# A change to a kernel

A Trainium2 kernel in raw Bass for eight cores. Each change is traced through the code before it is run; then its result is given, and at the end why.

## The inputs

From the reference program:

~~~python
kernel_name = 'mk_macaron_d1_jaxref_r4_f9b17d'
~~~

The reference program's inputs, by name, type and shape, before any split over the cores:

~~~text
L0_attn_x: float32 [4, 512, 512]
L0_attn_Wq: float32 [2048, 512]
L0_attn_Wk: float32 [2048, 512]
L0_attn_Wv: float32 [2048, 512]
L0_attn_Wa: float32 [2048, 512]
L0_attn_ba: float32 [2048]
L0_attn_Wb: float32 [16, 512]
L0_attn_bb: float32 [16]
L0_attn_qconv_w: float32 [2048, 4]
L0_attn_qconv_b: float32 [2048]
L0_attn_kconv_w: float32 [2048, 4]
L0_attn_kconv_b: float32 [2048]
L0_attn_vconv_w: float32 [2048, 4]
L0_attn_vconv_b: float32 [2048]
L0_attn_Wg: float32 [2048, 512]
L0_attn_Wo: float32 [512, 2048]
L0_attn_ln_w: float32 [128]
L0_attn_ln_b: float32 [128]
L0_ffn_lut: float32 [16]
L0_ffn_gate_idx: int32 [1376, 512]
L0_ffn_up_idx: int32 [1376, 512]
L0_ffn_down_idx: int32 [512, 1376]
~~~

## The kernel

This version passes the check below. Parts that the changes do not touch are left out, as marked.

~~~python
from contextlib import ExitStack
import concourse.bass as bass
from concourse import mybir
F32 = mybir.dt.float32
F32R = mybir.dt.float32r
BF16 = mybir.dt.bfloat16
I32 = mybir.dt.int32
U8 = mybir.dt.uint8
U16 = mybir.dt.uint16
ALU = mybir.AluOpType
ACT = mybir.ActivationFunctionType
CORES = 8
P = 128
B, T, HID = 4, 512, 512
H, D, K = 16, 128, 4
N = H
INTER, LUT = 1376, 16
KH = HID // P
OT = (INTER + P - 1) // P
OLAST = INTER - (OT - 1) * P
TT = T // P
EPS = 1e-5
TL = T * B // CORES
TO = TL // P
SUP, BLK = 32, 8
# ... lines 26 to 30 left out
GU_AT = [2 * KH * P * o for o in range(OT)]
# ... lines 32 to 38 left out
def after(eng, sem, n):
    if n > 0:
        eng.wait_ge(sem, n)
# ... lines 42 to 53 left out
def identity_step(pool, ident, sem):
    pool.memset(ident[:, :], 0.0).then_inc(sem, 1)
    pool.wait_ge(sem, 1)
    pool.affine_select(out=ident[:, :], in_=ident[:, :], compare_op=ALU.not_equal, fill=1.0, base=0,
                       pattern=[[-1, P]], channel_multiplier=1).then_inc(sem, 1)
def row_stats(dve, x, n, st, mv, ve, stats):
# ... lines 60 to 65 left out
    dve.tensor_scalar(ve[:, :], mv[:, :, 1], EPS, None, ALU.add).then_inc(stats, 1)
# ... lines 67 to 74 left out
def quantised_ffn(nc, xt, ident, x, lut, idx_d, gu_d, wd_d, W, w, w_in):
    with ExitStack() as ctx:
# ... lines 77 to 94 left out
        half = s_.sb("half", [P, TT])
# ... lines 96 to 170 left out
        def _(pool):
            identity_step(pool, ident, consts_done)
            pool.memset(half[:, :], -0.5).then_inc(consts_done, 1)
# ... lines 174 to 177 left out
            pool.tensor_tensor(rstd[:, :], ve[:, :], half[:, :], ALU.pow).then_inc(rstd_done, 1)
        @block.tensor
        def _(pe):
            pe.wait_ge(consts_done, 2)
            pe.wait_ge(xn_done, TT)
            for k in range(KH):
                for t in range(TT):
                    last = pe.transpose(po[k][:, t * P:(t + 1) * P], xn[:, t, k * P:(k + 1) * P], ident[:, :])
                last.then_inc(tp_done, 1)
            pe.wait_ge(tp_free, KH)
            for o in range(OT):
                m = rows(o)
                pe.wait_ge(look, STEP * (o + 1))
                for mat, (bank, sem) in enumerate(((pg, gate_done), (pu, up_done))):
                    after(pe, sil_done if mat == 0 else h_done, o)
                    for k in range(KH):
                        last = pe.matmul(bank[0:m, :], weight(o, mat, k), xnT[:, k, :], start=(k == 0), stop=(k == KH - 1))
                    last.then_inc(sem, 1)
            for p in range(OT, PIECES):
                pe.wait_ge(look, STEP * (p + 1))
                first = 2 * (p - OT)
                pe.wait_ge(h_done, min(first + 2, OT))
                for t in range(TT):
                    for a in range(first, min(first + 2, OT)):
                        m = rows(a)
                        last = pe.matmul(po[t][:, :], hT[0:m, a, t * P:(t + 1) * P],
                                         lev[p % 2][0:m, 0, (a - first) * HID:(a - first + 1) * HID],
# ... lines 205 to 207 left out
        def _(act):
# ... lines 209 to 244 left out
            for p in range(PIECES):
# ... lines 246 to 251 left out
                if p == 0:
                    for k in range(KH):
                        act.wait_ge(tp_done, k + 1)
                        act.activation(xnT[:, k, :], po[k][:, :], ACT.Copy).then_inc(tp_free, 1)
# ... lines 256 to 259 left out
        def _(dve):
# ... lines 261 to 312 left out
            for t in range(TT):
                dve.wait_ge(o_done, TT * (WP - 1) + t + 1)
                dve.scalar_tensor_tensor(xt[:, t, :], po[t][:, :], 0.5, xt[:, t, :], ALU.mult, ALU.add).then_inc(y_done, 1)
MATS = "kvqag"
BACK = K // 2 * 2
def projections(nc, xt, ident, w, w_in, x1, live, k_d, v_d, a_d, q_d, g_d, b_d, gk_d, gq_d, W, cw_d, ba, Wb, bb):
    with ExitStack() as ctx:
# ... lines 320 to 338 left out
        FT, QT, BT = T // P, TL // P, P // BLK
        same = s_.sb("same", [P, BT, BLK])
# ... lines 341 to 348 left out
        half = s_.sb("half", [P, TT])
# ... lines 350 to 379 left out
        def _(sp):
# ... lines 381 to 390 left out
            for i in range(H // HC):
                hs = slice(i * HC, (i + 1) * HC)
# ... lines 393 to 411 left out
        def _(pool):
            pool.memset(half[:, :], -0.5).then_inc(consts_done, 1)
            pool.wait_ge(consts_done, 1)
            pool.wait_ge(stats, 2 * TT + 1)
            pool.tensor_tensor(rstd[:, :], ve[:, :], half[:, :], ALU.pow).then_inc(rstd_done, 1)
# ... lines 417 to 430 left out
        def _(pe):
            pe.wait_ge(xn_done, TT)
            for k in range(KH):
                after(pe, tp_free, k - 1)
                for t in range(TT):
                    last = pe.transpose(tp[k % 2][:, t * P:(t + 1) * P], xn[:, t, k * P:(k + 1) * P], ident[:, :])
# ... lines 437 to 442 left out
            def gram(h):
# ... lines 444 to 447 left out
                for f in range(FT):
# ... lines 449 to 451 left out
                    else:
                        both = kqh.rearrange("p (i c) t -> p i c t", c=QSUP)[:, 1:3, 4 * (f - QT):4 * (f - QT) + 4, :]
                        bank = tp[0][:, QT * P:] if f == FT - QT else tp[1][:, 0:QT * P]
                        last = pe.matmul(bank, own, both, start=True, stop=True)
# ... lines 456 to 458 left out
            for n, (h, m) in enumerate(UNITS):
# ... lines 460 to 472 left out
                if n == 0:
                    pe.wait_ge(b_done, 2)
                    for f in range(FT):
                        last = pe.transpose(tp[1][:, f * N:(f + 1) * N], be[:, 1, f * P:(f + 1) * P], ident[0:H, 0:H])
# ... lines 477 to 483 left out
        def _(act):
# ... lines 485 to 487 left out
            def split_w(n):
# ... lines 489 to 491 left out
                act.activation(wh[h % 2][:, i, :, :], w[h % 2][:, i, :, :], ACT.Copy).then_inc(wh_done, 1)
            for n in range(M):
                split_w(n)
            for k in range(KH):
                act.wait_ge(tp_done, k + 1)
                act.activation(xh[:, k, :], tp[k % 2][:, :], ACT.Copy).then_inc(xh_done, 1)
                act.activation(xnT[:, k, :], tp[k % 2][:, :], ACT.Copy).then_inc(tp_free, 1)
# ... lines 499 to 504 left out
            for n, (h, m) in enumerate(UNITS):
# ... lines 506 to 526 left out
                if m == "a":
                    act.wait_ge(silu_done, conv_no(M * h) + 1)
                    after(act, gram_mm, h - 1)
                    act.activation(kc[h % 2][:, :].rearrange("p (c t) -> p c t", t=SUP), res_of(h, "k"), ACT.Copy).then_inc(kc_done, 1)
                if n == 0:
                    act.wait_ge(nbT_mm, 1)
                    act.activation(nbT[:, :, :].rearrange("p f n -> p (f n)"), tp[1][:, 0:FT * N], ACT.Copy).then_inc(nbT_done, 1)
# ... lines 534 to 536 left out
        def _(dve):
# ... lines 538 to 548 left out
            dve.tensor_scalar(be[:, 1, :], be[:, 0, :], -1.0 / D, None, ALU.mult).then_inc(b_done, 1)
# ... lines 550 to 561 left out
            def blocks_of(h):
                dve.wait_ge(gram_cut, 2 * h + 2)
                for out, chunks in ((gk[:, 0:FT - QT + 1, h, :], gm[:, 0:FT - QT + 1, :]), (gk[:, FT - 1:, h, :], gm[:, FT:FT + 1, :]),
                                    (gq[:, :, h, :], gm[:, FT - 1::QT, :])):
                    ins = dve.tensor_reduce(out, chunks.rearrange("p f (b t) -> p f t b", t=BLK), mybir.AxisListType.X, ALU.add)
                ins.then_inc(gram_done, 1)
            for n, (h, m) in enumerate(UNITS):
                if m not in "kvq":
                    if m == "a":
                        silu(n - 1)
                    elif h:
# ... lines 573 to 580 left out
                for j in range(1, K):
                    if j > 1:
                        dve.wait_ge(taps, (K - 2) * c + j - 1)
                    ins = dve.scalar_tensor_tensor(yt[:, j:wdt], p[:, 0:wdt - j], cw[:, h, i, K - 1 - j:K - j], yt[:, j:wdt],
                                                   ALU.mult, ALU.add)
# ... lines 586 to 593 left out
def scan(nc, k_d, v_d, a_d, q_d, b_d, gk_d, gq_d, o, al_d):
    with ExitStack() as ctx:
        s_ = Space(nc, ctx, "sc")
        GR = 2
        HG = N // GR
        HEADS = [slice(g * HG, (g + 1) * HG) for g in range(GR)]
        TILE = P // SUP
        TG = HG // TILE
        CB = HG * BLK
        two = lambda name, shape: [s_.sb(f"{name}{u}", shape) for u in range(2)]
# ... lines 604 to 611 left out
        HB = BLK // 2
# ... lines 613 to 621 left out
        W = two("W", [P, NB - 1, HG, BLK])
        WF = two("WF", [P, HG, SUP])
        wS = two("wS", [CB, D])
        wF = two("wF", [P, TG, D])
        X = [s_.sb(f"X{g}", [CB, NB - 1, 2, HG * (SUP - BLK)]) for g in range(GR)]
        kx = s_.sb("kx", [P, NB, N, BLK])
        XF = [s_.sb(f"XF{g}", [P, TG, 2, TILE * SUP]) for g in range(GR)]
        kS = two("kS", [P, GR * TG, D])
        S = two("S", [P, HG, D])
        aT = s_.sb("aT", [N, D])
        Ab = s_.sb("Ab", [P, N, D])
        ident = s_.sb("ident", [P, P])
        busy = s_.sb("busy", [P, 512], BF16)
        mask = s_.sb("mask", [CB, HG])
        mask_t = s_.sb("mask_t", [P, TILE])
        pU = s_.ps("pU")
        pZ = s_.ps("pZ", GR)
        pC = s_.ps("pC", GR)
        pX = s_.ps("pX")
        pT = s_.ps("pT")
        pW = s_.ps("pW")
        sem, sems = s_.sem, s_.sems
        consts, cleared = sem("consts"), sem("cleared")
        CONSTS, CLEARED = 8, 13
        in_done, v_in, gq_in = sems("in_done", 2), sems("v_in", 2), sems("gq_in", 2)
        g_in = sem("g_in")
        kb_done, r_done, dp_step, de_done = (sem(x) for x in ("kb_done", "r_done", "dp_step", "de_done"))
        f_done, n_step = sem("f_done"), sem("n_step")
        x_mm, x_out, kx_done = (sem(x) for x in ("x_mm", "x_out", "kx_done"))
        t_mm, t_out, al_st, al_ld = (sem(x) for x in ("t_mm", "t_out", "al_st", "al_ld"))
        dq_done = sem("dq_done")
        z_mm, w_mm, w_out, c_mm, u_mm = (sems(x, GR) for x in ("z_mm", "w_mm", "w_out", "c_mm", "u_mm"))
        chain, w_done, wf_done, zf, z_add = (sems(x, GR) for x in ("chain", "w_done", "wf_done", "zf", "z_add"))
        r_out = sems("r_out", GR)
        s_dec, s_sum, os_done = (sems(x, GR) for x in ("s_dec", "s_sum", "os_done"))
        om_done, o_step = sem("om_done"), sem("o_step")
        block = ctx.enter_context(nc.Block())
        def is_q(c):
            return c >= QSUP
        def nq(c):
            return max(0, c - QSUP)
        def loads(c):
            return 16 * sum(4 if is_q(i) else 3 for i in range(c % 2, c + 1, 2))
        def blocks(ap):
            return ap.rearrange("p n (j t) -> p j n t", j=NB)
        CH = 9
        CHAIN = NB * CH
# ... lines 669 to 675 stand in the diff
        kt_no = lambda c, g: g if c == 0 else al_no(c - 1) + 1 + g
        wf_no = lambda c, g: al_no(c) + 1 + GR + g
        def x_no(c, p):
            return p if c == 0 else XS + XALL * (c - 1) + p + min(p // 2, GR)
        def xf_no(c, g):
            return x_no(c + 1, 2 * g + 1) + 1
        def pc(g, c, j):
            c, rem = (c, SUP - (j + 1) * BLK) if j < NB - 1 else (c + 1, SUP)
            w = (1 + is_q(c)) * HG * rem
            return pC[g][:, 0:w].rearrange("p (i n t) -> p i n t", i=1 + is_q(c), n=HG)
        def incoming(g, c, j):
# ... lines 687 to 700 stand in the diff
        def keys(eng, c):
            u = c % 2
            eng.wait_ge(in_done[u], loads(c))
            if c >= 2:
                eng.wait_ge(x_mm, x_no(c - 2, XS - 1) + 1)
                if c >= 3:
                    eng.wait_ge(x_mm, xf_no(c - 3, GR - 1) + 1)
                for g in range(GR):
                    after(eng, z_mm[g], c - 2)
            eng.tensor_tensor(kbq[u][:, 0, :, :], k[u][:, :, :], b[u][:, 1, :, :], ALU.mult).then_inc(kb_done, 1)
        @block.sync
        def _(sp):
            def load(c):
                u = c % 2
                if c >= 2:
                    sp.wait_ge(kb_done, c - 1)
                    sp.wait_ge(dp_step, DP * (c - 1))
                    sp.wait_ge(r_done, c - 1)
                    sp.wait_ge(kx_done, c - 1)
                    sp.wait_ge(x_mm, xf_no(c - 2, GR - 1) + 1)
                    sp.wait_ge(t_mm, kt_no(c - 2, GR - 1) + 1)
                    if is_q(c - 2):
                        for g in range(GR):
                            sp.wait_ge(z_mm[g], c - 1)
                for dst, src in ((k, k_d), (a, a_d)):
                    sp.dma_start(dst[u][:, :, :], src[:, c]).then_inc(in_done[u], 16)
                sp.dma_start(b[u][:, :, :, :], b_d[c:c + 1].broadcast_to([P, 2, N, SUP])).then_inc(in_done[u], 16)
                if is_q(c):
                    sp.dma_start(kbq[u][:, 1, :, :], q_d[:, c - QSUP]).then_inc(in_done[u], 16)
            def load_grams(c):
                after(sp, f_done, c)
                after(sp, n_step, 12 * (c - 1) + 6)
                for j in range(NB):
                    src = gk_d[c:c + 1, j, 1:].rearrange("c t n s -> c t (n s)").broadcast_to([P, BLK - 1, N * BLK])
                    sp.dma_start(Gr[:, :, j, :, :].rearrange("p t n s -> p t (n s)"), src).then_inc(g_in, 16)
            def load_values(c):
                u = c % 2
                if c >= 2:
                    for g in range(GR):
                        sp.wait_ge(chain[g], CHAIN * (c - 1))
                    after(sp, om_done, BLK * nq(c - 1))
                sp.dma_start(r[u][:, :, :], v_d[:, c]).then_inc(v_in[u], 16)
            def load_queries(c):
                u = c % 2
                after(sp, o_step, BLK * nq(c - 1))
                sp.dma_start(Gq[u][:, :, :, :, :], gq_d[c - QSUP:c - QSUP + 1].broadcast_to([P, NB, BLK, N, BLK])).then_inc(gq_in[u], 16)
# ... lines 747 to 749 left out
            for c in range(NSUP):
                if c < LAST:
                    load(c + 1)
                if c < LAST - 1:
# ... lines 754 to 756 left out
                    for g in range(GR):
                        after(sp, s_dec[g], c)
                    sp.dma_start(Ab[:, :, :], al_d[c:c + 1].broadcast_to([P, N, D])).then_inc(al_ld, 16)
                if c < LAST:
# ... lines 761 to 765 left out
        def _(pool):
            identity_step(pool, ident, consts)
# ... lines 768 to 776 left out
            pool.affine_select(out=mask_t[:, :], in_=mask_t[:, :], compare_op=ALU.is_ge, fill=0.0, base=0,
                               pattern=[[-SUP, TILE]], channel_multiplier=1).then_inc(consts, 1)
            pool.wait_ge(consts, 7)
            pool.affine_select(out=mask_t[:, :], in_=mask_t[:, :], compare_op=ALU.is_ge, fill=0.0, base=SUP - 1,
                               pattern=[[SUP, TILE]], channel_multiplier=-1).then_inc(consts, 1)
            pool.wait_ge(consts, CONSTS)
            pool.wait_ge(cleared, CLEARED)
            def decays(c):
                u = c % 2
                if c >= 2:
                    for g in range(GR):
# ... lines 788 to 810 left out
            def solve_rows(c):
                u = c % 2
                pool.wait_ge(g_in, 16 * NB * (c + 1))
                pool.wait_ge(dp_step, DP * (c + 1))
                if c >= 2:
                    for g in range(GR):
                        pool.wait_ge(chain[g], CHAIN * (c - 1))
                n = 12 * c
                dec = Dp[:, :, :, :, :].rearrange("p j n s t -> p (j n) s t")
                gram = Gr[:, :, :, :, :].rearrange("p t j n s -> p t (j n) s")
                for h in range(2):
                    kn = KN[u][:, h, :, :, :, :].rearrange("p j n t s -> p (j n) t s")
                    for t in range(1, HB):
                        at = HB * h + t
                        pool.tensor_tensor(kn[:, :, t, 0:t], gram[:, at - 1, :, HB * h:at], dec[:, :, HB * h:at, at], ALU.mult).then_inc(n_step, 1)
                pool.tensor_tensor(KF[u][:, :, :, :, :].rearrange("p j n t s -> p (j n) t s"),
                                   gram[:, HB - 1:, :, 0:HB].rearrange("p t n s -> p n t s"),
                                   dec[:, :, 0:HB, HB:BLK].rearrange("p n s t -> p n t s"), ALU.mult).then_inc(f_done, 1)
                f = KN[u][:, :, :, :, :, :].rearrange("p h j n t s -> p (h j n) (t s)")
                pool.wait_ge(n_step, n + 6)
                pool.tensor_tensor(pq[:, :, 0:2], f[:, :, 9:15:5], f[:, :, 4:10:5], ALU.mult).then_inc(n_step, 1)
                pool.tensor_tensor(pq[:, :, 2:3], f[:, :, 14:15], f[:, :, 8:9], ALU.mult).then_inc(n_step, 1)
                pool.wait_ge(n_step, n + 8)
                pool.tensor_tensor(f[:, :, 8:14:5], f[:, :, 8:14:5], pq[:, :, 0:2], ALU.add).then_inc(n_step, 1)
                pool.tensor_tensor(f[:, :, 12:13], f[:, :, 12:13], pq[:, :, 2:3], ALU.add).then_inc(n_step, 1)
                pool.wait_ge(n_step, n + 10)
                pool.tensor_tensor(pq[:, :, 2:3], f[:, :, 13:14], f[:, :, 4:5], ALU.mult).then_inc(n_step, 1)
                pool.wait_ge(n_step, n + 11)
                pool.tensor_tensor(f[:, :, 12:13], f[:, :, 12:13], pq[:, :, 2:3], ALU.add).then_inc(n_step, 1)
            def q_pairs(c):
                u = c % 2
                pool.wait_ge(gq_in[u], 16 * (nq(c) // 2 + 1))
                for s in range(BLK):
                    f = Gq[u][:, :, s, :, s:]
                    pool.tensor_tensor(f, f, Dp[:, :, :, s, s + 1:], ALU.mult).then_inc(dq_done, 1)
            def o_mult(c):
                u = c % 2
                pool.wait_ge(dq_done, BLK * nq(c + 1))
                for lo, hi in ((0, NB),) if c < LAST else ((0, NB - 1), (NB - 1, NB)):
                    for g in range(GR):
                        pool.wait_ge(r_out[g], NB * nq(c) + hi)
                    for s in range(BLK):
                        f = Gq[u][:, lo:hi, s, :, s:]
                        e = blocks(r[u][:, :, :])[:, lo:hi, :, s:s + 1]
                        ins = pool.tensor_tensor(f, f, e.broadcast_to([P, hi - lo, N, BLK - s]), ALU.mult)
                        if hi == NB:
                            ins.then_inc(om_done, 1)
# ... lines 858 to 864 stand in the diff
            pool.wait_ge(kb_done, 1)
            keys(pool, 1)
            for c in range(NSUP):
                if c and is_q(c - 1):
                    o_mult(c - 1)
                if c < LAST:
                    decays(c + 1)
                    solve_rows(c + 1)
                if c < LAST - 1:
                    state_decay(c, 0)
                    state_decay(c, 1)
                if c < LAST and is_q(c + 1):
                    q_pairs(c + 1)
                if c + 2 < NSUP:
                    keys(pool, c + 2)
            o_mult(LAST)
        @block.tensor
        def _(pe):
            def turn(no, srcs):
                after(pe, t_out, no)
                for i, src in enumerate(srcs):
                    rows_ = src.shape[1]
                    last = pe.transpose(pT[0:rows_, i * D:(i + 1) * D], src, ident[:, :])
                last.then_inc(t_mm, 1)
            def tiles(t, first):
                return [t[:, first + TILE * i:first + TILE * (i + 1), :].rearrange("p n t -> p (n t)") for i in range(TG)]
            def k_tiles(c, g):
                pe.wait_ge(in_done[c % 2], loads(c))
                turn(kt_no(c, g), tiles(k[c % 2], g * HG))
            def decay_rows(c):
                pe.wait_ge(dp_step, DP * (c + 1))
                turn(al_no(c), [suf[c % 2][:, 0, :]])
            def cross(c, j, g):
                u, rem = c % 2, SUP - (j + 1) * BLK
                if j == 0 and g == 0:
                    pe.wait_ge(kx_done, c + 1)
                    pe.wait_ge(kb_done, c + 1)
                    pe.wait_ge(in_done[u], loads(c))
                after(pe, x_out, x_no(c, GR * j + g))
                for i in range(1 + is_q(c)):
                    last = pe.matmul(pX[0:CB, i * HG * rem:(i + 1) * HG * rem], kx[:, j, HEADS[g], :].rearrange("p n t -> p (n t)"),
                                     kbq[u][:, i, HEADS[g], (j + 1) * BLK:], start=True, stop=True)
                last.then_inc(x_mm, 1)
            def cross_super(c, g):
                Q = 1 + is_q(c + 1)
                after(pe, x_out, xf_no(c, g))
                for t in range(TG):
                    hs = slice(g * HG + t * TILE, g * HG + (t + 1) * TILE)
                    for i in range(Q):
                        at = (t * Q + i) * P
                        last = pe.matmul(pX[:, at:at + P], k[c % 2][:, hs, :].rearrange("p n t -> p (n t)"),
                                         kbq[(c + 1) % 2][:, i, hs, :], start=True, stop=True)
                last.then_inc(x_mm, 1)
            def z_start(c, g):
# ... lines 919 to 925 stand in the diff
                    last = pe.matmul(zbank(g)[:, 0:1 + is_q(c), n, :], S[g][:, n, :],
                                     kbq[u][:, 0:1 + is_q(c), g * HG + n, :], start=True, stop=True)
                last.then_inc(z_mm[g], 1)
            def turn_w(c, g, j):
                n = NB * c + j
                pe.wait_ge(w_done[g], (NB - 1) * c + j + 1)
                pe.wait_ge(zf[g], n + 1)
                if is_q(c):
                    pe.wait_ge(os_done[g], NB * nq(c) + j + 1)
                    pe.wait_ge(r_out[g], NB * nq(c) + j + 1)
                pe.transpose(pC[g][0:CB, 0:D], W[g][:, j, :, :].rearrange("p n t -> p (n t)"), ident[:, :]).then_inc(w_mm[g], 1)
            def correct(c, g, j):
                pe.wait_ge(x_out, x_no(c, GR * j + g) + 1)
                pe.wait_ge(w_out[g], (NB - 1) * c + j + 1)
                w = (1 + is_q(c)) * HG * (SUP - (j + 1) * BLK)
                pe.matmul(pC[g][:, 0:w], wS[g][:, :], X[g][:, j, :, :].rearrange("p i x -> p (i x)")[:, 0:w],
                          start=True, stop=True).then_inc(c_mm[g], 1)
            def correct_super(c, g):
                Q = 1 + is_q(c + 1)
                pe.wait_ge(wf_done[g], WFS * (c + 1))
                turn(wf_no(c, g), tiles(WF[g], 0))
                if is_q(c):
                    pe.wait_ge(os_done[g], NB * nq(c + 1))
                    pe.wait_ge(r_out[g], NB * nq(c + 1))
                pe.wait_ge(x_out, xf_no(c, g) + 1)
                pe.wait_ge(t_out, wf_no(c, g) + 1)
                for t in range(TG):
                    last = pe.matmul(pc(g, c, NB - 1)[:, :, t * TILE:(t + 1) * TILE, :], wF[g][:, t, :], XF[g][:, t, 0:Q, :],
# ... lines 954 to 973 stand in the diff
                    pe.matmul(pW[:, :], busy[:, 0:P], busy[:, :], start=True, stop=True)
            pe.wait_ge(consts, CONSTS)
            pe.wait_ge(cleared, CLEARED)
            stay_busy(FILL_START)
            for g in range(GR):
                k_tiles(0, g)
            for p in range(XS):
                cross(0, p // GR, p % GR)
                stay_busy(FILL_CROSS)
            for c in range(NSUP):
                more = c < LAST
                for p in range(XALL if more else XS):
                    j, g = p // GR, p % GR
                    if j < NB - 1:
                        turn_w(c, g, j)
                    else:
                        correct_super(c, g)
                    if j < NB - 1 and more:
                        cross(c + 1, j, g)
                    if j < NB - 1:
                        correct(c, g, j)
                    if p == 0 and more:
                        decay_rows(c)
                    for u in updates(c, p):
                        update(*u)
                    if more and p in (3, 5):
                        z_start(c + 1, p // 4)
                    if more and p in (4, 5):
                        k_tiles(c + 1, p - 4)
                    if more and p in (1, 3):
                        cross_super(c, p // 2)
                    stay_busy((FILLQ if is_q(c) else FILLS)[p])
        @block.scalar
        def _(act):
            def ends(c):
                u = c % 2
                act.wait_ge(dp_step, DP * c + BLK)
                for g in range(GR):
                    after(act, wf_done[g], WFS * (c - 1))
                act.activation(DE[u][:, :, :, :], Dp[:, :, :, :, BLK], ACT.Copy).then_inc(de_done, 1)
            def turn(no, dst, n=TG, lanes=P):
                act.wait_ge(t_mm, no + 1)
                act.activation(dst, pT[0:lanes, 0:n * D], ACT.Copy).then_inc(t_out, 1)
            def copy_k(c, g):
                after(act, u_mm[g], ROWS * (c - 1))
                turn(kt_no(c, g), kS[c % 2][:, g * TG:(g + 1) * TG, :].rearrange("p t d -> p (t d)"))
            def copy_decays(c):
                after(act, al_st, 16 * c)
                turn(al_no(c), aT[:, :], 1, N)
            def order_k(c):
                act.wait_ge(in_done[c % 2], loads(c))
                if c:
                    act.wait_ge(x_mm, x_no(c - 1, XS - 1) + 1)
                act.activation(kx[:, :, :, :], blocks(k[c % 2][:, :, :]), ACT.Copy).then_inc(kx_done, 1)
            def masked(dst, src, mask_, ins_of):
                for n in range(mask_.shape[1]):
                    ins = act.activation(dst[..., n, :], src[..., n, :], ACT.Copy, scale=mask_[:, n:n + 1])
                ins.then_inc(ins_of, 1)
            def x_mask(c, j, g):
                Q, rem = 1 + is_q(c), SUP - (j + 1) * BLK
                w = Q * HG * rem
                act.wait_ge(x_mm, x_no(c, GR * j + g) + 1)
                after(act, c_mm[g], NB * (c - 1) + j + 1)
                split = lambda ap: ap.rearrange("p (i n t) -> p i n t", i=Q, n=HG)
                masked(split(X[g][:, j, :, :].rearrange("p i x -> p (i x)")[:, 0:w]), split(pX[0:CB, 0:w]), mask, x_out)
            def xf_mask(c, g):
                Q = 1 + is_q(c + 1)
                act.wait_ge(x_mm, xf_no(c, g) + 1)
# ... lines 1042 to 1050 stand in the diff
            for g in range(GR):
                copy_k(0, g)
            ends(0)
            for p in range(XS):
                x_mask(0, p // GR, p % GR)
            for c in range(NSUP):
                more = c < LAST
                if more:
                    order_k(c + 1)
                for p in range(XALL if more else XS):
                    j, g = p // GR, p % GR
                    if j < NB - 1:
                        act.wait_ge(w_mm[g], (NB - 1) * c + j + 1)
                        after(act, c_mm[g], NB * c + j)
                        act.activation(wS[g][:, :], pC[g][0:CB, 0:D], ACT.Copy).then_inc(w_out[g], 1)
                    else:
                        after(act, u_mm[g], ROWS * c)
                        turn(wf_no(c, g), wF[g][:, :, :].rearrange("p t d -> p (t d)"))
                    if j < NB - 1 and more:
# ... lines 1070 to 1077 stand in the diff
                        xf_mask(c, p // 2)
                    if more and p == XS:
                        ends(c + 1)
        @block.vector
        def _(dve):
            def at(c, j):
                return CHAIN * c + CH * j
            def begin(c, g, j):
                u, n, Q = c % 2, at(c, j), is_q(c)
                rb, rp = r[u][:, HEADS[g], j * BLK:(j + 1) * BLK], solved(g, c, j)
                if j == 0 and g == 0:
                    dve.wait_ge(dp_step, DP * (c + 1))
                    dve.wait_ge(r_done, c + 1)
                src, zc = z0[:, :, :], incoming(g, c, j)
                if c or j:
                    m = NB * c + j
                    dve.wait_ge(c_mm[g], m)
                    dve.wait_ge(zf[g], m)
                    dve.tensor_tensor(zc, zt[g][:, 0:1 + Q, :, j * BLK:], zc, ALU.add).then_inc(z_add[g], 1)
                    dve.wait_ge(z_add[g], m)
                    src = rp
                after(dve, chain[g], n)
                dve.tensor_tensor(rp, src, D0[u][:, j, HEADS[g], 0:BLK], ALU.mult).then_inc(chain[g], 1)
                dve.wait_ge(chain[g], n + 1)
                dve.tensor_tensor(rp, rb, rp, ALU.add).then_inc(chain[g], 1)
                if Q:
                    dve.tensor_tensor(o[:, nq(c), HEADS[g], j * BLK:(j + 1) * BLK], zc[:, 1, :, 0:BLK], D0[u][:, j, HEADS[g], 1:],
                                      ALU.mult).then_inc(os_done[g], 1)
            def mult(c, g, j, i):
                u, n = c % 2, at(c, j) + 2 + (0, 2, 5)[i]
                f = KF[u][:, j, HEADS[g]] if i == 1 else KN[u][:, i // 2, j, HEADS[g]]
                x = solved(g, c, j)[:, :, HB * (i // 2):HB * (i // 2) + HB]
                if j == 0 and i == 0:
                    dve.wait_ge(f_done, c + 1)
                    dve.wait_ge(n_step, 12 * (c + 1))
                dve.wait_ge(chain[g], n)
                dve.tensor_tensor(tmp[g][:, :, :, :], f, mid(x, 2, HB), ALU.mult).then_inc(chain[g], 1)
            def total(c, g, j, i):
                n = at(c, j) + 3 + (0, 2, 5)[i]
                x = solved(g, c, j)
                dst = (x[:, :, 0:HB], red[g][:, :, :], x[:, :, HB:])[i]
                dve.wait_ge(chain[g], n)
                dve.tensor_reduce(dst, tmp[g][:, :, :, :], mybir.AxisListType.X, ALU.add).then_inc(chain[g], 1)
            def lower(c, g, j):
                x = solved(g, c, j)[:, :, HB:]
                dve.wait_ge(chain[g], at(c, j) + 6)
                dve.tensor_tensor(x, red[g][:, :, :], x, ALU.add).then_inc(chain[g], 1)
            def finish(c, g, j):
                u = c % 2
                src, dec = solved(g, c, j), DE[u][:, j, HEADS[g], :]
                if j == 0:
                    dve.wait_ge(de_done, c + 1)
                dve.wait_ge(chain[g], at(c, j + 1))
                if is_q(c):
                    dve.tensor_copy(r[u][:, HEADS[g], j * BLK:(j + 1) * BLK], src).then_inc(r_out[g], 1)
                if j == NB - 1 and c == LAST:
                    return
                if j < NB - 1:
                    after(dve, w_mm[g], (NB - 1) * (c - 1) + j + 1)
                    after(dve, wf_done[g], WFS * c)
                    dve.tensor_tensor(W[g][:, j, :, :], dec, src, ALU.mult).then_inc(w_done[g], 1)
                else:
                    dve.tensor_tensor(WF[g][:, :, j * BLK:], dec, src, ALU.mult).then_inc(wf_done[g], 1)
            def carry(c, g, j):
                Q = is_q(c)
                rem = SUP - (j + 1) * BLK
                A = mid(mid(D0[c % 2][:, j, HEADS[g], BLK], 2, rem), 1, 1 + Q)
                zn = zt[g][:, 0:1 + Q, :, (j + 1) * BLK:]
                if c or j:
                    dve.tensor_tensor(zn, A, incoming(g, c, j)[:, :, :, BLK:], ALU.mult).then_inc(zf[g], 1)
                else:
                    dve.memset(zn, 0.0).then_inc(zf[g], 1)
            def carry_super(c, g):
                Q = is_q(c + 1)
                A = mid(mid(suf[c % 2][:, 0, HEADS[g]], 2, SUP), 1, 1 + Q)
                dve.wait_ge(z_mm[g], c + 1)
                dve.wait_ge(z_add[g], NB * c + NB - 1)
                dve.tensor_tensor(zt[g][:, 0:1 + Q, :, :], zbank(g)[:, 0:1 + Q], A, ALU.mult).then_inc(zf[g], 1)
            def to_end(c, g):
                dve.wait_ge(w_done[g], (NB - 1) * (c + 1))
                after(dve, t_mm, wf_no(c - 1, g) + 1 if c else 0)
                dst = WF[g][:, :, 0:SUP - BLK].rearrange("p n (j s) -> p j n s", s=BLK)
                dve.tensor_tensor(dst, W[g][:, :, :, :], mid(suf[c % 2][:, 1:NB, HEADS[g]], 3, BLK), ALU.mult).then_inc(wf_done[g], 1)
            def o_add(c, s):
                u = c % 2
                ov = blocks(o[:, nq(c), :, :])[:, :, :, s:]
                if s == 0:
                    for g in range(GR):
                        dve.wait_ge(os_done[g], NB * nq(c + 1))
# ... lines 1167 to 1172 stand in the diff
            for u in range(2):
                dve.memset(KN[u][:, :, :, :, :, :], 0.0).then_inc(cleared, 1)
                dve.memset(D0[u][:, :, :, 0:1], 1.0).then_inc(cleared, 1)
                dve.memset(suf[u][:, :, :], 1.0).then_inc(cleared, 1)
                dve.memset(S[u][:, :, :], 0.0).then_inc(cleared, 1)
            dve.wait_ge(cleared, CLEARED - 2)
            for u in range(2):
                dve.memset(KN[u][:, :, :, :, :, :].rearrange("p h j n t s -> p (h j n) (t s)")[:, :, ::HB + 1], 1.0).then_inc(cleared, 1)
            dve.wait_ge(cleared, CLEARED)
            keys(dve, 0)
            def spare(c):
                w = {}
                def put(cond, key, fn, *args):
# ... lines 1186 to 1191 stand in the diff
                put(more, (3, "second", 2), carry_super, c, 1)
                for i in range(BLK):
                    put(c > 0 and is_q(c - 1), (1 + i // 4, "second", 1 + i % 4), o_add, c - 1, i)
                return w
            for c in range(NSUP):
                more = c < LAST
                work = spare(c)
                def between(*key):
                    for fn, args in work.get(key, ()):
                        fn(*args)
                for j in range(NB):
                    begin(c, 0, j)
                    mult(c, 0, j, 0)
                    if j < NB - 1:
                        carry(c, 0, j)
                    total(c, 0, j, 0)
                    between(j, "first", 2)
                    mult(c, 0, j, 1)
                    between(j, "first", 4)
                    begin(c, 1, j)
                    total(c, 0, j, 1)
                    mult(c, 1, j, 0)
                    lower(c, 0, j)
                    total(c, 1, j, 0)
                    mult(c, 0, j, 2)
                    mult(c, 1, j, 1)
                    total(c, 0, j, 2)
                    total(c, 1, j, 1)
                    finish(c, 0, j)
                    lower(c, 1, j)
                    if j < NB - 1:
                        carry(c, 1, j)
                    between(j, "second", 0)
                    between(j, "second", 1)
                    mult(c, 1, j, 2)
                    between(j, "second", 2)
                    between(j, "second", 3)
                    total(c, 1, j, 2)
                    between(j, "second", 4)
                    finish(c, 1, j)
            for s in range(BLK):
                o_add(LAST, s)
def out_ffn(nc, o, g_d, x1, out, Wo, lnw_d, lnb_d, gu_d, wd_d):
    with ExitStack() as ctx:
        s_ = Space(nc, ctx, "ou")
        C = TL // SUP
        wo = s_.sb("wo", [P, H, HID])
# ... lines 1239 to 1244 left out
        COLS = N * SUP // P
# ... lines 1246 to 1257 left out
        half = s_.sb("half", [P, 1])
        rstd = s_.sb("rstd", [P, TO])
        ident = s_.sb("ident", [P, P])
# ... lines 1261 to 1293 left out
        def _(pool):
            identity_step(pool, ident, consts_done)
            pool.memset(half[:, :], -0.5).then_inc(consts_done, 1)
            pool.memset(avg[:, :], 1.0 / D).then_inc(consts_done, 1)
            pool.memset(busy[:, :], 1.0).then_inc(consts_done, 1)
            pool.wait_ge(consts_done, 5)
            for i in range(2):
                pool.wait_ge(e_done, i + 1)
                h = slice(i * C // 2 * COLS, (i + 1) * C // 2 * COLS)
                pool.tensor_tensor(rs[:, h], ve[:, h], half[:, :].broadcast_to([P, C // 2 * COLS]), ALU.pow).then_inc(r_done, 1)
            for t in range(TO):
                pool.wait_ge(stats, 3 * t + 3)
                pool.tensor_tensor(rstd[:, t:t + 1], va[:, t:t + 1], half[:, :], ALU.pow).then_inc(rstd_done, 1)
        @block.tensor
        def _(pe):
            def stay_busy(n, bank):
                for _ in range(n):
                    pe.matmul(bank[:, :], busy[:, 0:P], busy[:, :], start=True, stop=True)
# ... lines 1312 to 1314 left out
            def var(c):
                pe.wait_ge(sq_done, c + 1)
                for i in range(COLS):
                    at = c * COLS + i
                    last = pe.matmul(pr[:, at:at + 1], flat(sq[c % R][:, :, :])[:, i * P:(i + 1) * P], avg[:, 0:1],
                                     start=True, stop=True)
                last.then_inc(v_done, 1)
            def spread(c):
                pe.wait_ge(r_done, 1 + c // (C // 2))
                after(pe, n_done, c - 1)
                for i in range(COLS):
                    at = c * COLS + i
                    last = pe.matmul(pv[c % 2][:, i * P:(i + 1) * P], rs[:, at:at + 1].broadcast_to([P, P]), ident[:, :],
# ... lines 1328 to 1349 left out
            for k in range(KH):
                after(pe, tp_free, k - 1)
                for t in range(TO):
                    last = pe.transpose((pt, pr)[k % 2][:, t * P:(t + 1) * P], xn[:, t, k * P:(k + 1) * P], ident[:, :])
# ... lines 1354 to 1356 left out
            for a in range(OT):
                m = rows(a)
                after(pe, h_done, a - 1)
                for mat, (bank, s) in enumerate(((pm, gate_done), (pv, up_done))):
                    for k in range(KH):
                        at = GU_AT[a] + (mat * KH + k) * m
                        last = pe.matmul(bank[a % 2][0:m, 0:TL], gu[:, at:at + m], xnT[:, k, :], start=(k == 0), stop=(k == KH - 1))
# ... lines 1364 to 1372 left out
        def _(act):
# ... lines 1374 to 1385 left out
            for k in range(KH):
                act.wait_ge(tp_done, k + 1)
                act.activation(xnT[:, k, :], (pt, pr)[k % 2][:, 0:TL], ACT.Copy).then_inc(tp_free, 1)
# ... lines 1389 to 1394 left out
        def _(dve):
# ... lines 1396 to 1406 left out
            for c in range(C):
                centre(c)
                if c % (C // 2) == C // 2 - 1:
                    dve.wait_ge(v_done, c + 1)
                    h = slice((c + 1 - C // 2) * COLS, (c + 1) * COLS)
                    dve.tensor_scalar(ve[:, h], pr[:, h], EPS * D, None, ALU.add).then_inc(e_done, 1)
# ... lines 1413 to 1419 left out
            for t in range(TO):
                dve.wait_ge(p_done, t + 1)
                dve.tensor_tensor(x[:, t, :], x[:, t, :], po[t][:, :], ALU.add).then_inc(x2_done, 1)
# ... lines 1423 to 1427 left out
                dve.tensor_scalar(va[:, t:t + 1], mv[:, t, 1:2], EPS, None, ALU.add).then_inc(stats, 1)
# ... lines 1429 to 1436 left out
            for t in range(TO):
                dve.wait_ge(o_done, t + 1)
                dve.scalar_tensor_tensor(x[:, t, :], po[t][:, :], 0.5, x[:, t, :], ALU.mult, ALU.add).then_inc(y_done, 1)
def program(nc, t):
# ... lines 1441 to 1445 left out
    b_d, al_d = scratch("b_d", [NSUP, 2, N, SUP]), scratch("al_d", [NSUP, N, D])
    gk_d, gq_d = scratch("gk_d", [NSUP, NB, BLK, N, BLK]), scratch("gq_d", [NSUP - QSUP, NB, BLK, N, BLK])
    with ExitStack() as ctx:
        s_ = Space(nc, ctx, "ab")
        xt, ident = s_.sb("xt", [P, TT, HID]), s_.sb("ident", [P, P])
        w, w_in = [s_.sb(f"w{j}", [P, len(MATS), KH, P]) for j in range(2)], s_.sems("w_in", 2)
        quantised_ffn(nc, xt, ident, t["x"], t["lut"], t["idx"], gu_d, wd_d, t["W"], w, w_in)
        projections(nc, xt, ident, w, w_in, x1, t["live"], k_d, v_d, a_d, q_d, g_d, b_d, gk_d, gq_d,
# ... lines 1454 to 1457 left out
def kernel(**inputs):
# ... lines 1459 to 1466 left out
    per_head = lambda W: W.reshape(H, D, KH, P).transpose(0, 3, 2, 1)
    conv = np.stack([np.concatenate([g[n + "conv_w"], g[n + "conv_b"][:, None]], axis=1).reshape(H, D, K + 1) for n in "kvq"], axis=2)
    shared = {
        "lut": g["lut"], "idx": np.concatenate(pieces, axis=1),
        "W": np.stack([per_head(g["W" + m]) for m in MATS], axis=2),
        "conv": conv.transpose(1, 0, 2, 3), "ba": g["ba"].reshape(H, D).T, "Wb": g["Wb"].T, "bb": g["bb"],
        "Wo": g["Wo"].T.reshape(H, D, HID).transpose(1, 0, 2), "ln_w": g["ln_w"], "ln_b": g["ln_b"],
# ... lines 1474 to 1476 left out
    for c in range(CORES):
        b, half = divmod(c, T // TL)
        pad = T - TL * (half + 1)
# ... lines 1480 to 1488 left out
~~~

## The check

Each version is built for the chip and then run in the instruction-level simulator with its race detector on. The run must end, and the outputs must be finite and agree with the reference within bounds. A version can fail by a data race, a semaphore race, a deadlock, NaN or inf, wrong values, a read of memory that it has not written, or a refusal by the build. The simulator fills memory that was never written with NaN and refuses most reads of bytes that still belong to an earlier tile. The race detector takes semaphore waits and drains, with what follows from them, as order. Queue order serves between TensorE's matmuls and transposes, except in the row-tile case below; on another engine it does not order a compute instruction's write after an earlier compute instruction's read, whatever the distance. It also counts as data races, when nothing orders them, two engines on one PSUM bank and 32-partition quadrant, reads included; two matmuls from different row tiles of one tiling mode into one bank and quadrant; and two Pool instructions in which different Q7 cores both read or both write the same 16 partitions, the cores being counted from each operand's start partition. A wait on an engine's compute instruction covers its earlier compute instructions. Most reads of SBUF or PSUM bytes last written under another tensor's name are refused, padding included.

## Change 1, to the kernel above

~~~diff
--- before.py
+++ after.py
@@ -669,7 +669,7 @@
         DP = BLK + NB
         XS = GR * (NB - 1)
         XALL = XS + GR
-        ROWS = TILE
+        ROWS, SUMS = TILE, 2
         WFS = 2
         LAST = NSUP - 1
         al_no = lambda c: GR + (2 * GR + 1) * c
@@ -687,14 +687,13 @@
             return pc(g, c, j - 1) if j else pc(g, c - 1, NB - 1)
         def solved(g, c, j):
             return incoming(g, c, j)[:, 0, :, 0:BLK]
-        def u_bank(g, i):
-            bank = (pU if i % 2 else pZ[0]) if g == 0 else pZ[1 - i % 2]
-            return bank[:, 0:TG * D]
+        def u_bank(g, b):
+            return pZ[g] if b else pU
         def zbank(g):
             return pZ[g][:, :].rearrange("p (i n t) -> p i n t", i=2, t=SUP)
         FILL_START, FILL_CROSS = 8, 3
         FILLS, FILLQ = (4, 4, 4, 4, 4, 4, 2, 8), (3, 3, 3, 3, 3, 3, 2, 6)
-        UPDATES = {6: ((0, 0), (0, 1), (0, 2)), 7: ((0, 3), (1, 0)), 0: ((1, 1),), 1: ((1, 2),), 2: ((1, 3),)}
+        UPDATES = {6: [(0, i) for i in range(TILE)], 0: [(1, i) for i in range(TILE)]}
         def updates(c, p):
             of = c if p >= XS else c - 1
             return [(of, i, r_) for i, r_ in UPDATES.get(p, ()) if 0 <= of < LAST - 1]
@@ -858,7 +857,7 @@
             def state_decay(c, g):
                 pool.wait_ge(al_ld, 16 * (c + 1))
                 pool.wait_ge(z_mm[g], c + 1)
-                after(pool, s_sum[g], ROWS * c)
+                after(pool, s_sum[g], SUMS * c)
                 pool.tensor_tensor(S[g][:, :, :], S[g][:, :, :], Ab[:, HEADS[g], :], ALU.mult).then_inc(s_dec[g], 1)
             decays(0)
             solve_rows(0)
@@ -919,7 +918,8 @@
                 u = c % 2
                 pe.wait_ge(kb_done, c + 1)
                 pe.wait_ge(in_done[u], loads(c))
-                after(pe, s_sum[1], ROWS * (c - 2) + ROWS)
+                for i in range(GR):
+                    after(pe, s_sum[i], SUMS * (c - 1))
                 if c >= 2:
                     pe.wait_ge(zf[g], NB * (c - 1))
                 for n in range(HG):
@@ -954,20 +954,17 @@
                                      start=True, stop=True)
                 last.then_inc(c_mm[g], 1)
             def update(c, g, i):
-                if i == 0:
+                if i >= 2:
+                    pe.wait_ge(u_mm[g], ROWS * c + i - 1)
+                elif i:
                     pe.wait_ge(zf[g], NB * (c + 1))
-                elif g == 0 and i == 1:
-                    after(pe, s_sum[0], ROWS * c)
-                elif i == 1:
-                    pe.wait_ge(s_sum[0], ROWS * c + 3)
+                elif g:
+                    pe.wait_ge(s_sum[0], SUMS * c + 1)
                 else:
-                    pe.wait_ge(s_sum[g], ROWS * c + i - 1)
-                at = slice(SUP * i, SUP * (i + 1))
-                pe.wait_ge(s_dec[g], c + 1)
-                pe.matmul(u_bank(g, i), ident[:, :], S[g][:, i::TILE, :], start=True, stop=False)
+                    after(pe, s_sum[1], SUMS * c - 1)
+                at, half = slice(SUP * i, SUP * (i + 1)), u_bank(g, i % 2)[:, i // 2 * TG * D:]
                 for t in range(TG):
-                    last = pe.matmul(u_bank(g, i)[:, t * D:(t + 1) * D], kS[c % 2][at, g * TG + t, :], wF[g][at, t, :],
-                                     start=False, stop=(t == TG - 1))
+                    last = pe.matmul(half[:, t * D:(t + 1) * D], kS[c % 2][at, g * TG + t, :], wF[g][at, t, :], start=True, stop=True)
                 last.then_inc(u_mm[g], 1)
             def stay_busy(n):
                 for _ in range(n):
@@ -1042,9 +1039,6 @@
                 after(act, c_mm[g], NB * c)
                 masked(XF[g][:, :, 0:Q, :].rearrange("p t i (n s) -> p t i n s", n=TILE),
                        pX[:, 0:TG * Q * P].rearrange("p (t i n s) -> p t i n s", t=TG, i=Q, n=TILE), mask_t, x_out)
-            def copy_state(c, g, i):
-                act.wait_ge(u_mm[g], ROWS * c + i + 1)
-                act.activation(S[g][:, i::TILE, :], u_bank(g, i).rearrange("p (t d) -> p t d", d=D), ACT.Copy).then_inc(s_sum[g], 1)
             act.wait_ge(consts, CONSTS)
             act.wait_ge(cleared, CLEARED)
             order_k(0)
@@ -1070,8 +1064,6 @@
                         x_mask(c + 1, j, g)
                     if p == 0 and more:
                         copy_decays(c)
-                    for u in updates(c, p):
-                        copy_state(*u)
                     if more and p in (4, 5):
                         copy_k(c + 1, p - 4)
                     if more and p in (1, 3):
@@ -1167,6 +1159,12 @@
                 dve.wait_ge(om_done, BLK * nq(c) + s + 1)
                 after(dve, o_step, BLK * nq(c) + s)
                 dve.tensor_tensor(ov, ov, Gq[u][:, :, s, :, s:], ALU.add).then_inc(o_step, 1)
+            def add_update(c, g, b):
+                dve.wait_ge(s_dec[g], c + 1)
+                dve.wait_ge(u_mm[g], ROWS * c + b + 3)
+                part = S[g][:, :, :].rearrange("p (t k b) d -> p k t b d", k=2, b=2)[:, :, :, b]
+                new = u_bank(g, b)[:, :].rearrange("p (k t d) -> p k t d", k=2, d=D)
+                dve.tensor_tensor(part, new, part, ALU.add).then_inc(s_sum[g], 1)
             dve.memset(busy[:, :], 1.0).then_inc(cleared, 1)
             dve.memset(z0[:, :, :], 0.0).then_inc(cleared, 1)
             dve.memset(Dp[:, :, :, :, :].rearrange("p j n s t -> p (j n) (s t)")[:, :, 1::BLK + 2], 1.0).then_inc(cleared, 1)
@@ -1186,6 +1184,11 @@
                     if cond:
                         w.setdefault(key, []).append((fn, args))
                 more = c < LAST
+                if 0 <= c - 1 < LAST - 1:
+                    put(True, (0, "first", 4), add_update, c - 1, 0, 0)
+                    put(True, (0, "second", 4), add_update, c - 1, 0, 1)
+                    put(True, (1, "first", 4), add_update, c - 1, 1, 0)
+                    put(True, (1, "second", 0), add_update, c - 1, 1, 1)
                 put(more, (3, "first", 2), to_end, c, 0)
                 put(more, (3, "first", 4), carry_super, c, 0)
                 put(more, (3, "second", 0), to_end, c, 1)
~~~

### Trace

1. The hunks in order.
 - Constants: `ROWS` stays `TILE` = 4 and `SUMS` = 2 is new.
 - `u_bank(g, b)` becomes whole banks: `pU` for b=0 (both groups) and `pZ[g]` for b=1. `UPDATES` puts four updates of group 0 at p=6 and four of group 1 at p=0 of the next super.
 - `state_decay` (Pool) waits for `s_sum[g]` at `SUMS * c`.
 - `z_start` (PE) waits for both `s_sum` at 2(c-1).
 - `update` drops the identity matmul and the `s_dec` wait. It writes 256-column halves with start and stop both true.
 - `copy_state` and its calls leave ACT.
 - `add_update` appears on DVE: it reads one bank and S, writes S and increments `s_sum`. Four `put` calls place it.

2. Sizes and indices. HG = 8, TG = 2, D = 128, NB = 4, XS = 6, XALL = 8, and LAST = NSUP - 1 = 15 if 512 tokens are cut by 32. Update i reads partitions 32i..32i+31 of `kS` and `wF`, tile t, so the head inside the group is 4t+i. It writes columns 256*(i//2) + 128t of bank i%2. `add_update` views S as `(t k b)`, so head = 4t+2k+b, and the bank as `(k t d)`. With i = 2k+b both sides name the same head. For b=0 updates 0 and 2 fill columns 0..255 and 256..511, so all 512 columns are written before the read. For b=1 updates 1 and 3 do the same.

3. Is the new DVE operand legal? `part` has free dims k (step 256), t (step 512) and d; `new` has k, t, d contiguous. That is three free dims in fp32, with one tensor input in PSUM and one in SBUF. The Trainium skill's PSUM page allows at most one PSUM tensor input for VectorE, and here only `new` is one. The output is the same view as the second input, element for element. Legal.

4. Does `start=True` of update 2 destroy what update 0 wrote in `pU`? The same PSUM page says the flag clears has_written bits over the bank, not data. No matmul here accumulates afterwards: every one has `start=True, stop=True`. The t=0 result survives t=1 for the same reason. Closed.

5. Row tiles. Updates 0 and 2 are different row tiles writing all quadrants of `pU`; queue order is not enough. `pe.wait_ge(u_mm[g], ROWS * c + i - 1)` gives 4c+1 for i=2, which is the completion of update 0, and 4c+2 for i=3, which is update 1. Updates 0/1 and 2/3 use different banks, as do 1/2.
 - Across groups in `pU`: update(c,1,0) waits for `s_sum[0]` ≥ 2c+1, i.e. `add_update(c,0,0)`, which waited for `u_mm[0]` ≥ 4c+3 and so covers updates 0 and 2.
 - update(c,0,0) waits for `s_sum[1]` ≥ 2c-1, i.e. `add_update(c-1,1,0)`. At c=0 the argument is -1 and `after` skips it; nothing used `pU` before.
 - At c=5: 9 = 2*4+1, correct.

6. `pZ[g]`. Its earlier writer is z_start(c+1,g) at p=3 or 5. Its reader is `carry_super(c,g)`, which waits for `z_mm[g]` ≥ c+1. `zf[g]` gains three `carry` and one `carry_super` per super, so NB*(c+1) means that read is complete. Update 1 waits for exactly this, and update 3 follows update 1. The next writer is z_start(c+2,g), whose wait is `SUMS * (c+1)` on both groups, after `add_update(c,g,1)` read the bank. At the end, z_start(15) needs 28; updates run for of = 0..13, giving 2*14 = 28. Closed.

7. The state S. Pool multiplies after `z_mm[g]` ≥ c+1 (PE has read S for z_start(c+1)) and after `s_sum[g]` ≥ 2c (both adds of c-1). DVE adds after `s_dec[g]` ≥ c+1. z_start(c+2) reads after both sums. So S = S*Ab + U, in the same order of values as before. The two adds of one group touch even and odd heads. Could a coarser comparison find an unordered pair on DVE? Several waits on `chain` stand between the slots, for instance `dve.wait_ge(chain[g], n)` in the `mult` and `total` between (1,"first",4) and (1,"second",0), and they cover the earlier add. Closed either way.

8. Does the removed `s_dec` wait or ACT copy leave an overwriter of `wF` or `kS` free? In ACT, `copy_k(c+1,g)` waits for `u_mm[g]` ≥ 4c, covering the c-1 updates that read the same `kS` half. The `wF` turn waits for 4c. At c=14 this is 56 = 4*14, met by c=0..13. PE reads `wF` after `pe.wait_ge(t_out, wf_no(c, g) + 1)` in `correct_super`. For g=1 the updates are at p=0 of c+1, after `correct_super(c,1)` at p=7. `Ab` reload waits for `s_dec` in sp, unchanged. Closed.
 Did other buffers lean on the removed order? `pX` uses `x_out`, `pT` uses `t_out`, `kx` uses `kx_done` and `x_mm`, and `aT` uses `al_st`; each has its own wait in the printed lines. The waits in `decays` at 788 to 810 are left out. Pool's old transitive order came from ACT copies before p=6 of super c-1, while `ends(c)` runs at p=6. It could therefore not have protected `Dp` there.

9. Deadlock, DVE against PE. In super c+1, `add_update(c,0,0)` stands at (0,"first",4). It needs update(c,0,2), issued at p=6 of c. That needs `zf[0]` from (3,"first",4) of super c and `s_sum[1]` ≥ 2c-1 from j=1 of super c: both earlier. PE at p=0 of c+1 first runs turn_w, which needs `finish(c+1,0,0)`. DVE reaches that after the first add. Then `cross`, `correct` and `decay_rows` run, then the group 1 updates, which need `s_sum[0]` ≥ 2c+1, already met. `begin(c+1,0,1)` needs `correct(c+1,0,0)`, which PE issues before those updates. `add_update(c,1,0)` at (1,"first",4) needs update(c,1,2) at p=0; `add_update(c,1,1)` at (1,"second",0) needs update 3. z_start(c+2,0) at p=3 of c+1 follows turn_w(c+1,1,1), which needs `finish(c+1,1,1)`, later in DVE order than all four adds. No cycle.

10. Deadlock, DVE against Pool and sp. `add_update(c,0,0)` needs `state_decay(c,0)`, in Pool iteration c after solve_rows(c+1), which DVE's `mult` needs anyway. `state_decay` needs z_start(c+1,g) at p=3/5 of c, `s_sum[g]` ≥ 2c from super c, and the `Ab` load. The load needs `copy_decays(c)` at p=0 of c and `s_dec` ≥ c. All of these precede DVE super c+1. Lines 754-756 are left out, but nothing printed there depends on the new adds beyond what `s_dec` did. No cycle.

11. The slots. `between` is called for ("first", 4), ("second", 4) and ("second", 0). The condition `0 <= c - 1 < LAST - 1` gives c = 1..14, i.e. updates 0..13, matching `updates`. Three of the semaphores that the updates use still have one incrementing engine each: `s_sum` on DVE, `u_mm` on PE, `s_dec` on Pool.

12. Weighing. Banks, row tiles, S, counts and cross-engine order all close. The riskiest new access is update 2 or 3 writing the bank of another row tile, closed by `pe.wait_ge(u_mm[g], ROWS * c + i - 1)`. Next is the DVE read of `pZ[g]`, closed by z_start's wait on both sums. The forecast is that the version passes.

Verdict before the run: it passes the check (chance of passing: 90 in 100).

### Result

The version passed the check. It also gave the right result on a Trainium2 chip.

## Why change 1 passed

A near version failed with a data race:

~~~text
PsumBankConflict: PSUM bank conflict (core 0): PE WRITE(sc_pU0) and the earlier PE WRITE(sc_pU0) both use PSUM bank 0, partitions 0-31, and nothing orders them: the earlier instruction is PE instruction #1305 and engine PE is only synchronized with PE instructions through #1301. PSUM collision: two Tensor Engine matmuls from different row tiles (stationary operands at SBUF partitions 0 and 32, tiling mode 32x128) write the same PSUM bank quadrant (partitions 0-127 and 0-127) without ordering. The PE array runs different row tiles of one tiling mode concurrently; on trn2 this is NRT error 1004 (PSUM_COLLISION) at 4 or more fp32 columns per matmul and silently wrong sums at 1-2 columns.
[cut]
~~~

From that version to this one (the hunks that bear on the fault; 3 others are left out):

~~~diff
--- before.py
+++ after.py
@@ -670,5 +670,5 @@
         XS = GR * (NB - 1)
         XALL = XS + GR
-        ROWS = TILE // 2
+        ROWS, SUMS = TILE, 2
         WFS = 2
         LAST = NSUP - 1
@@ -688,11 +688,11 @@
         def solved(g, c, j):
             return incoming(g, c, j)[:, 0, :, 0:BLK]
-        def u_bank(g, i):
-            return (pU, pZ[0], pZ[1], pU)[2 * g + i][:, :]
+        def u_bank(g, b):
+            return pZ[g] if b else pU
         def zbank(g):
             return pZ[g][:, :].rearrange("p (i n t) -> p i n t", i=2, t=SUP)
         FILL_START, FILL_CROSS = 8, 3
         FILLS, FILLQ = (4, 4, 4, 4, 4, 4, 2, 8), (3, 3, 3, 3, 3, 3, 2, 6)
-        UPDATES = {6: ((0, 0),), 7: ((0, 1),), 0: ((1, 0),), 1: ((1, 1),)}
+        UPDATES = {6: [(0, i) for i in range(TILE)], 0: [(1, i) for i in range(TILE)]}
         def updates(c, p):
             of = c if p >= XS else c - 1
@@ -954,14 +955,15 @@
                 last.then_inc(c_mm[g], 1)
             def update(c, g, i):
-                if g == i:
-                    after(pe, s_sum[1 - g], ROWS * (c + g) - g)
+                if i >= 2:
+                    pe.wait_ge(u_mm[g], ROWS * c + i - 1)
+                elif i:
+                    pe.wait_ge(zf[g], NB * (c + 1))
+                elif g:
+                    pe.wait_ge(s_sum[0], SUMS * c + 1)
                 else:
-                    pe.wait_ge(zf[g], NB * (c + 1))
-                for n in range(2 * i, 2 * i + 2):
-                    at = slice(SUP * n, SUP * (n + 1))
-                    for t in range(TG):
-                        to = (n - 2 * i) * TG + t
-                        last = pe.matmul(u_bank(g, i)[:, to * D:(to + 1) * D], kS[c % 2][at, g * TG + t, :], wF[g][at, t, :],
-                                         start=True, stop=True)
+                    after(pe, s_sum[1], SUMS * c - 1)
+                at, half = slice(SUP * i, SUP * (i + 1)), u_bank(g, i % 2)[:, i // 2 * TG * D:]
+                for t in range(TG):
+                    last = pe.matmul(half[:, t * D:(t + 1) * D], kS[c % 2][at, g * TG + t, :], wF[g][at, t, :], start=True, stop=True)
                 last.then_inc(u_mm[g], 1)
             def stay_busy(n):
@@ -1158,9 +1160,9 @@
                 after(dve, o_step, BLK * nq(c) + s)
                 dve.tensor_tensor(ov, ov, Gq[u][:, :, s, :, s:], ALU.add).then_inc(o_step, 1)
-            def add_update(c, g, i):
+            def add_update(c, g, b):
                 dve.wait_ge(s_dec[g], c + 1)
-                dve.wait_ge(u_mm[g], ROWS * c + i + 1)
-                part = S[g][:, :, :].rearrange("p (t n) d -> p n t d", n=TILE)[:, 2 * i:2 * i + 2]
-                new = u_bank(g, i).rearrange("p (n t d) -> p n t d", n=2, d=D)
+                dve.wait_ge(u_mm[g], ROWS * c + b + 3)
+                part = S[g][:, :, :].rearrange("p (t k b) d -> p k t b d", k=2, b=2)[:, :, :, b]
+                new = u_bank(g, b)[:, :].rearrange("p (k t d) -> p k t d", k=2, d=D)
                 dve.tensor_tensor(part, new, part, ALU.add).then_inc(s_sum[g], 1)
             dve.memset(busy[:, :], 1.0).then_inc(cleared, 1)
~~~

The easiest place to break is the four row tiles of one group. `update(c, g, i)` takes its stationary operand from partitions 32i to 32i+31. Updates 0 and 2 both write `pU`, and updates 1 and 3 both write `pZ[g]`. Disjoint columns do not help: the rule, from the near version's message and the PSUM page, is that different row tiles of one tiling mode may not write the same bank and quadrant unordered. Queue order on TensorE does not serve here.

The order comes from `pe.wait_ge(u_mm[g], ROWS * c + i - 1)`. With `ROWS` = 4, update 2 waits for 4c+1 (update 0) and update 3 for 4c+2 (update 1). Neighbours in the queue use different banks.

Between groups, `pe.wait_ge(s_sum[0], SUMS * c + 1)` follows an add that waited for 4c+3. `z_start` waits for both groups' sums before it rewrites `pZ`.

The near version ran `for n in range(2 * i, 2 * i + 2)` inside one update. There n = 0 and n = 1 wrote one `u_bank(g, i)` back to back, and `u_mm` rose only at the end, so no wait could stand between them. Its message names exactly this: `sc_pU0`, stationary partitions 0 and 32, tiling mode 32x128. The pair is the n = 0 and n = 1 matmuls of an update (g, i) = (0, 0): the only other update that writes `pU` there is (1, 1), whose operands start at partitions 64 and 96. That version on a chip: not run.

The trace in hindsight. The forecast was right. Step 5 decided it: it saw that queue order is not enough between row tiles and closed the pair with the values 4c+1 and 4c+2. The near version's message confirms that this was the real risk. Step 6 closed `pZ[g]` on both sides; its 28 = 2*14 recounts correctly. 

Step 8 left `decays` open in part and step 10 the lines of sp, both left out of the print. Step 2 took `LAST` = 15 on the condition "if 512 tokens are cut by 32". The simulator pass settles the doubts about races and deadlock for the simulator. For the chip, the correct run there shows a right result.

To carry over. When matmuls of one tiling mode whose stationary operands start at different 32-partition row tiles are moved into shared PSUM banks, check that a completion wait or an explicit drain stands between every two from different row tiles that write one bank and quadrant, even at disjoint columns. A single increment after both cannot provide it.
